# A change to a kernel

A Trainium2 kernel in raw Bass. Each change is traced through the code before it is run; then its result is given, and at the end why.

## The inputs

From the reference program:

~~~python
kernel_name = 'mk_sandwich_d1_jaxref_r8_d59c61'
~~~

The reference program's inputs, by name, type and shape:

~~~text
L0_attn_inputs: float32 [2, 1024, 128]
L0_attn_ln1_g: float32 [128]
L0_attn_ln1_b: float32 [128]
L0_attn_Wq: float32 [128, 16, 8]
L0_attn_Wk: float32 [128, 16, 8]
L0_attn_Wv: float32 [128, 16, 8]
L0_attn_Whq: float32 [16, 8, 32]
L0_attn_Whk: float32 [16, 8, 32]
L0_attn_Wo: float32 [16, 8, 128]
L0_attn_ln2_g: float32 [128]
L0_attn_ln2_b: float32 [128]
L0_attn_W1: float32 [128, 512]
L0_attn_b1: float32 [512]
L0_attn_W2: float32 [512, 128]
L0_attn_b2: float32 [128]
L0_ffn_ln1_w: float32 [4, 128]
L0_ffn_ln2_w: float32 [4, 128]
L0_ffn_wq: float32 [4, 128, 1024]
L0_ffn_wk: float32 [4, 128, 256]
L0_ffn_wv: float32 [4, 128, 256]
L0_ffn_wo: float32 [4, 1024, 128]
L0_ffn_wr: float32 [4, 128, 8]
L0_ffn_wg: float32 [4, 8, 128, 256]
L0_ffn_wu: float32 [4, 8, 128, 256]
L0_ffn_wd: float32 [4, 8, 256, 128]
~~~

## The kernel

This version passes the check below. Parts that the changes do not touch are left out, as marked.

~~~python
from contextlib import ExitStack
import numpy as np
import concourse.bass as bass
from concourse import mybir
F32 = mybir.dt.float32
F32R = mybir.dt.float32r
BF16 = mybir.dt.bfloat16
ALU = mybir.AluOpType
ACT = mybir.ActivationFunctionType
AX = mybir.AxisListType
P = 128
B, SEQ, D = 2, 1024, 128
TPB = SEQ // P
NT = B * TPB
H1, F1, NB, MLP = 16, 8, 32, 512
HG = 4
NG1 = H1 // HG
MCH = MLP // P
CLUSTER = 0.1
L, NH, NKV, HD, FF, E = 4, 16, 4, 64, 256, 8
GQ = NH // NKV
WE = 2 * FF + 2 * D
TRI = [t * (t + 1) // 2 for t in range(TPB + 1)]
NEG = -1.0e9
CH = 512
NCH = SEQ // CH
TPC = TPB // NCH
HEADS = NKV * B
ROW = [n // 2 % B for n in range(HEADS)]
GROUP = [n // 4 * 2 + n % 2 for n in range(HEADS)]
FIRST = [ROW.index(b) for b in range(B)]
LAST = [HEADS - 1 - ROW[::-1].index(b) for b in range(B)]
WG = GQ * HD + 2 * HD
def max_pieces(t):
    keys = (t + 1) * P
    return [(h, w, k0, min(k0 + CH, keys)) for k0 in range(0, keys, CH) for w in (max(1, CH // (keys - k0)),)
            for h in range(0, GQ, w)]
PIECES = [sum(len(max_pieces(i)) for i in range(t)) for t in range(TPB + 1)]
N_MAX2 = PIECES[TPB]
N_MAXED = N_MAX2 + 1
def chunk_maxima(n, c):
    return [("M", n, t, m) for t in range(c * TPC, (c + 1) * TPC) for m in range(len(max_pieces(t)))]
def projections(n, c):
    return [("P", n, c, u) for u in range(3)]
EARLY = projections(0, 0) + [("W", j) for j in range(TPB // 2)] + projections(0, 1) + chunk_maxima(0, 0) + [("J", 0, 0)]
MAIN = projections(1, 0) + chunk_maxima(0, 1) + [("J", 0, 1)] + projections(1, 1)
# ... lines 47 to 52 left out
N_PAIR = MAIN.index(("J", 0, 1)) + 1
BANK = {item: 6 + i % 2 for i, item in enumerate(EARLY)}
# ... lines 55 to 59 left out
UNITS = B * E * 4
EXPERTS = L * B * E
GATES = 4
NORMS = 4 * L
def unit(n):
    return n // UNITS, n // (UNITS // B) % B, n // 4 % E, n // 2 % 2, n % 2
STEPS = [(t, kt) for t in range(TPB) for kt in range(t + 1)]
# ... lines 67 to 69 left out
    for key, (_, after) in plan.items():
# ... lines 71 to 73 left out
    def passed(a, engine):
        return 0 if a[0] == engine or "land" in (a[0], engine) else handover + late * (a[0] == "tensor")
    def arrive(key):
        ready[key] = max([0] + [end[a] + passed(a, key[0]) for a in plan[key][1]])
    def start(key):
        if key[0] == "land":
            return ready[key]
        before = order["tensor"][-1][0] if order["tensor"] else "S"
        turn = key[0] == "tensor" and (key[1][0] in narrow) != (before in narrow)
        return max(ready[key], free.get(key[0], 0) + switch * turn)
# ... lines 84 to 92 left out
    def choice():
        if slack is None:
            return min(ready, key=lambda key: (start(key), priority.index(key[1][0])))
        first, engine = min((start(key), key[0]) for key in ready)
        near = [key for key in ready if key[0] == engine and start(key) <= first + slack.get(engine, 0)]
        return max(near, key=lambda key: chain[key] + first - start(key))
# ... lines 99 to 114 left out
    def stage(engine, name, cost, *after):
        plan[engine, name] = (cost, [a for a in after if a])
# ... lines 117 to 146 left out
CLUSTER_PREPARE = cluster_order(False, True)
CLUSTER_BOTH = cluster_order(True, True)
CLUSTER_ATTEND = cluster_order(True, False)
def network_order():
    plan, last = {}, {}
    def stage(engine, name, cost, *after):
        kind = engine, name[0]
        plan[engine, name] = (cost, [a for a in after if a] + ([last[kind]] if kind in last and engine != "land" else []))
        last[kind] = engine, name
    def ring(l, item):
        free = BEFORE[item]
        if free:
            return [reader(l, free)]
        q = 4 * l
        if BANK[item] >= 4:
            q, h = q + (BANK[item] < 6), BANK[item] % 2
            return [("scalar", ("Nh", q, h)), ("vector", ("Nl", q, h))]
        return [("vector", ("Hf", UNITS * l - 1))] if l else []
    def reader(l, item):
        return ("scalar" if item[0] in "JW" else "vector", (item[0], l, *item[1:]))
    def norm(q, b, ready, old, banks):
        for h in range(2):
            stage("scalar", ("Ns", q, h), 560, ready, ("tensor", ("T", q - 1, 1)) if q else None)
        stage("vector", ("Nv", q), 2400, ("scalar", ("Ns", q, 1)))
        stage("scalar", ("Nd", q), 1500, ("vector", ("Nv", q)))
        stage("vector", ("Nm", q), 2500, ("scalar", ("Nd", q)))
        for h in range(2):
            stage("tensor", ("T", q, h), 500, ("vector", ("Nm", q)), *banks[h])
            stage("scalar", ("Nh", q, h), 690, ("tensor", ("T", q, h)), *old)
            stage("vector", ("Nl", q, h), 740, ("scalar", ("Nh", q, h)))
    def experts_done(l, b):
        g = B * l + b
        for c in range(2):
            stage("scalar", ("Yc", g, c), 630, ("tensor", ("Y", (g * E + E - 1) * 4 + 2 * c + 1)), ("tensor", ("T", 4 * l + 2 + b, 1)))
            stage("tensor", ("Yt", g, c), 500, ("scalar", ("Yc", g, c)))
            stage("vector", ("Yx", g, c), 700, ("tensor", ("Yt", g, c)))
        stage("vector", ("Nc", 4 * (l + 1) + b), 1400, ("vector", ("Yx", g, 1)))
    def weights(l):
        stage("sync", ("Aw", l), 4500, ("vector", ("Nc", 4 * l - 1)) if l else None)
        stage("land", ("Aw", l), 2500, ("sync", ("Aw", l)))
        stage("scalar", ("Wa", l), 2200, ("land", ("Aw", l)), ("tensor", ("G", B * l - 1)) if l else None)
        stage("vector", ("Wb", l), 2600, ("scalar", ("Wa", l)))
# ... lines 189 to 232 left out
    def attended_step(l, g):
        def step(g):
            return (l, g // TRI[TPB], *STEPS[g % TRI[TPB]])
        _, n, t, kt = step(g)
        T = n * TPB + t
        def back(engine, what, k):
            return (engine, (what, *step(g - k))) if g >= k else None
        def tile(engine, what, k):
            return (engine, (what, l, *divmod(T - k, TPB))) if T >= k else None
        first = [("scalar", ("Si", UNITS * l - 1)), ("vector", ("Hf", UNITS * l - 1))] if l and g == 0 else []
# ... lines 243 to 258 left out
    def route(l, b):
        g, q = B * l + b, 4 * l + 2 + b
        stage("tensor", ("G", g), 3400, ("vector", ("Nl", q, 1)), *z_free(l, 5 * b + 2))
        stage("vector", ("Ga", g), 800, ("tensor", ("G", g)), ("gpsimd", ("A", l, HEADS - 1, NCH - 1, 2)))
        stage("scalar", ("Ge", g), 1500, ("vector", ("Ga", g)))
        stage("vector", ("Gb", g), 3600, ("scalar", ("Ge", g)), ("tensor", ("Gt", g - 1, 1)) if g else None)
        for h in range(2):
            stage("tensor", ("Gt", g, h), 500, ("vector", ("Gb", g)), *z_free(l, 5 * b + 3 + h))
            stage("scalar", ("Gc", g, h), 630, ("tensor", ("Gt", g, h)), ("land", ("Gd", g - 1)) if g else None)
        stage("sync", ("Gd", g), 600, ("scalar", ("Gc", g, 1)))
        stage("land", ("Gd", g), 3000, ("sync", ("Gd", g)))
    def z_free(l, z):
        if z < 2:
            return [("scalar", ("J", l, HEADS - 1, 1))]
        b, z = divmod(z - 2, 5)
        g, q = B * l + b, 4 * l + 2 + b
        return ([("scalar", ("Nh", q, z)), ("vector", ("Nl", q, z))] if z < 2 else [("vector", ("Ga", g))] if z == 2
                else [("scalar", ("Gc", g, z - 3))])
    def expert_weights(w):
        l, b = w // (B * E), w // E % B
        attended = ("tensor", ("S", l, HEADS - 1, TPB - 1, TPB - 1)) if w % (B * E) == 1 else None
        used = ("tensor", ("Y", 4 * w - 5)) if w > 1 else None
        if b:
            stage("sync", ("Er", w), 1050, ("land", ("Es", l * B * E + E - 1)), ("land", ("Es", l * B * E + E - 2)), used)
            stage("land", ("Er", w), 2500, ("sync", ("Er", w)))
            return
        past = (w - 2 if w % E > 1 else w - 2 - E) if w > 1 else None
        stage("sync", ("Ew", w), 1500, ("gpsimd", ("El", past)) if w > 1 else None, attended)
        stage("land", ("Ew", w), 2500, ("sync", ("Ew", w)))
        stage("scalar", ("Eh", w), 950, ("land", ("Ew", w)), used, ("land", ("Es", past)) if w > 1 else None, attended)
        stage("gpsimd", ("El", w), 2070, ("scalar", ("Eh", w)))
        stage("sync", ("Es", w), 900, ("gpsimd", ("El", w)))
        stage("land", ("Es", w), 2500, ("sync", ("Es", w)))
    def expert_unit(n):
        l, b, e, c, f = unit(n)
        w, k, g = n // 4, n // 2, B * l + b
        vacant = ("scalar", ("J", l, HEADS - 1, 1) if n % UNITS else ("S", l, HEADS - 1, TPB - 1, TPB - 1))
        start = [vacant, vacant] if n % UNITS < 2 else [("vector", ("Hw", n - 2)), ("vector", ("Hf", n - 2))]
        if f == 0:
            stage("sync", ("B", k), 400, ("land", ("Gd", g)), ("vector", ("Hw", 2 * k - 5)) if k > 2 else None)
            stage("land", ("B", k), 2900, ("sync", ("B", k)))
        split = ("land", ("Er", w)) if b else ("gpsimd", ("El", w))
        stage("tensor", ("Ug", n), 680, split, ("vector", ("Nl", 4 * l + 2 + b, c)), *start[:1], ("tensor", ("Uu", n - 1)) if n else None)
        stage("tensor", ("Uu", n), 680, ("tensor", ("Ug", n)), *start[1:])
        stage("scalar", ("Si", n), 610, ("tensor", ("Ug", n)))
        stage("vector", ("Hw", n), 690, ("scalar", ("Si", n)), ("land", ("B", k)), ("gpsimd", ("Hl", n - GATES)) if n >= GATES else None)
        stage("vector", ("Hf", n), 690, ("vector", ("Hw", n)), ("tensor", ("Uu", n)))
        stage("scalar", ("Hh", n), 630, ("vector", ("Hf", n)), ("tensor", ("Y", n - 3)) if n > 2 else None)
        stage("gpsimd", ("Hl", n), 1320, ("scalar", ("Hh", n)))
        bank = [("vector", ("O", l, HEADS - 1, TPB - 1))] if b == 0 else [("scalar", ("Gc", g, 1))]
        stage("tensor", ("Y", n), 650, ("gpsimd", ("Hl", n)), *(bank if e == 0 and f == 0 else []))
# ... lines 310 to 340 left out
NETWORK = network_order()
def ds(i, n=1):
    return bass.ds(i, n)
class Norm:
    def __init__(self, sem, name, kind, eps, src, out, turned=None):
        self.square = None
        self.kind, self.eps, self.src, self.out, self.turned = kind, eps, src, out, turned
        self.vec, self.act, self.ten = sem(name + "_vec"), sem(name + "_act"), sem(name + "_ten")
        self.centred = 6 if kind == "ln" else 0
        self.var_ready = self.centred + 5
        self.out_ready = self.centred + 10
        self.steps_vec = self.out_ready + (4 if turned else 0)
        self.steps_act = 5
        self.steps_ten = 4 if turned else 0
    def full(self, c):
        return self.out_ready + c + 1
def program(nc, x_in, ln1_g, ln1_b, Wq, Wk, Wv, Whq, Whk, Wo, ln2_g, ln2_b, W1, b1, W2, b2,
            f_ln1, f_ln2, wq, wk, wv, wo, wr, wg, wu, wd, cos_in, sin_in, out):
    with ExitStack() as ctx:
        def sem(name):
            return ctx.enter_context(nc.semaphore(name))
        def sb(name, shape, dt=F32, where=ctx):
            return where.enter_context(nc.sbuf_tensor(name, shape, dt))
        psA = ctx.enter_context(nc.psum_tensor("psA", [P, 6, 512], F32))
        psS, psM = psA[:, 0:4, :], psA[:, 4:6, :]
        psO = [ctx.enter_context(nc.psum_tensor(f"psO{i}", [P, 512], F32)) for i in range(2)]
# ... lines 367 to 370 left out
        normed = sb("normed", [P, NT, D])
# ... lines 372 to 393 left out
        first = ExitStack()
# ... lines 395 to 428 left out
        second = ExitStack()
        xh = sb("xh", [P, NT * P], F32R, where=second)
        xl = sb("xl", [P, NT * P], F32R, where=second)
# ... lines 432 to 436 left out
        cosT = sb("cosT", [P, SEQ], where=second)
        sinT = sb("sinT", [P, SEQ], where=second)
        maskq = sb("maskq", [P, P], BF16, where=second)
        maskk = sb("maskk", [P, P], BF16, where=second)
        ones64 = sb("ones64", [P, HD], where=second)
        def over(name, shape, dt, *others):
            below, above = ExitStack(), ExitStack()
            tile = sb(name, shape, dt, where=below)
            below.close()
            others = [sb(n, s, d, where=above) for n, s, d in others]
            above.close()
            sb(name + "_held", shape, dt, where=second)
            return [tile] + others
        qs2_0 = sb("qs2_0", [P, NCH, GQ, CH], F32R, where=second)
        qs2_1, hidh, hidl, est1 = over("qs2_1", [P, NCH, GQ, CH], F32R, ("hidh", [P, 3, 512], F32R), ("hidl", [P, 3, 512], F32R), ("est1", [P, WE], F32))
        qs2 = [qs2_0, qs2_1]
        ks = [sb(f"ks_{b}", [P, 2, SEQ], F32R, where=second) for b in range(B)]
        vv = [outer[:, :, :].rearrange("p t d -> p (t d)").rearrange("p (t n) -> p t n", t=TPB),
              sb("vv_1", [P, TPB, NKV * HD], where=second)]
        mxp = sb("mxp", [P, 2, GQ * TPC], where=second)
        mxq = sb("mxq", [P, NCH, GQ * TPC], where=second)
        mrow2 = [sb(f"mrow2_{c}", [GQ * TPC, P], F32R, where=second) for c in range(NCH)]
        prob, wst, wvst = over("prob", [P, 4, 512], F32, ("wst", [P, NKV, WG], F32), ("wvst", [P, NKV * HD], F32))
        psum_k = xw
        rden = sb("rden", [P, 256], where=second)
        att = sb("att", [P, 2, 256], where=second)
        wrs = sb("wrs", [P, E], where=second)
        wrp = sb("wrp", [P, 2, E], F32R, where=second)
        comb = sb("comb", [P, TPB, E], where=second)
        order = sb("order", [P, E], where=second)
        est = [sb("est0", [P, WE], where=second), est1]
        spread = sb("spread", [P, 3, 512], where=second)
        rab, tables = over("rab", [P, 2, 3, CH], F32, ("tables", [P, 2, TPB, 2, HD], F32))
        ra, rb = rab[:, 0, :, :], rab[:, 1, :, :]
        rbp, wrow, rt, r1 = over("rbp", [P, 3, CH], F32, ("wrow", [E, SEQ], F32), ("rt", [P, 6, TPB, E], F32), ("r1", [P, 4, TPB], F32))
        qs1_0, square2 = over("qs1_0", [P, NCH, GQ, CH], F32R, ("square2", [P, NT, D], F32))
        qs1_1, eh1, el1, gate = over("qs1_1", [P, NCH, GQ, CH], F32R, ("eh1", [P, WE], F32R), ("el1", [P, WE], F32R), ("gate", [P, GATES, 512], F32))
        qs1 = [qs1_0, qs1_1]
        eh = [sb("eh0", [P, WE], F32R, where=second), eh1]
        el = [sb("el0", [P, WE], F32R, where=second), el1]
        square2 = square2[:, :, :]
        nb = normed[:, 0:TPB, :]
        nbc = nb.rearrange("p t d -> p (t d)")
        qt = normed[:, TPB:NT, :].rearrange("p t d -> p (t d)").bitcast(F32R).rearrange("p (u n) -> p u n", u=2)
        second.close()
        routing = nc.dram_tensor("routing_weights", (L * B, E, SEQ), F32, kind="Internal").ap()
        halves = nc.dram_tensor("expert_weight_halves", (E, 2, P, WE), F32, kind="Internal").ap()
        kept = nc.dram_tensor("outer_kept", (P, NT * D), F32, kind="Internal").ap()
# ... lines 485 to 516 left out
        s_nt, s_nh, s_nl = sem("half_turned"), sem("x_high"), sem("x_low")
        s_rl, s_rv, s_re = sem("router_logits_in_psum"), sem("router_steps"), sem("router_exp")
        s_ct, s_cth, s_gd = sem("routing_weights_turned"), sem("routing_weights_copied"), sem("routing_weights_in_dram")
        s_qz = sem("q_stack2_zeroed")
        s_ew = [sem(f"expert_weights_loaded_{i}") for i in range(2)]
        s_wb = [sem(f"routing_weights_spread_{i}") for i in range(3)]
        s_eh, s_el = sem("expert_weights_high"), sem("expert_weights_low")
        s_es, s_er = ([sem(f"expert_weights_{what}_{i}") for i in range(2)] for what in ("kept", "loaded_again"))
        s_gg, s_gu, s_si, s_hf, s_hw, s_hh, s_hl = (sem("gate_in_psum"), sem("up_in_psum"), sem("silu"), sem("hidden_full"), sem("gate_weighted"),
                                              sem("hidden_high"), sem("hidden_low"))
        s_yd, s_yc, s_yt, s_yx = sem("down2_in_psum"), sem("experts_copied"), sem("experts_turned"), sem("experts_added")
        N_ROUTE = 19
        PV_FREE = 2 * TPB + 2
        N_CS2 = 8 + E + 5
        N_ATTN = HEADS * TRI[TPB]
        def half(t, b):
            return t[:, b * TPB:(b + 1) * TPB, :]
        def split(w):
            return w // (B * E) * E + w % E + 1
        def clips(q):
            return max(q - 1, 0)
        def norm_vector(v, n, run=0, gain=None, bias=None, start=()):
            for s, value in start:
                v.wait_ge(s, value)
            base, k = run * n.steps_vec, 0
            abase, tbase = run * n.steps_act, run * n.steps_ten
            def done(ins):
                nonlocal k
                k += 1
                ins.then_inc(n.vec, 1)
            def own():
                v.wait_ge(n.vec, base + k)
            x = n.src
            if n.kind == "ln":
                done(nc.vector.tensor_reduce(tot[:, :], n.src[:, :, :], AX.X, ALU.add))
                own()
                done(nc.vector.tensor_scalar(mean[:, :], tot[:, :], 1.0 / D, None, ALU.mult))
                own()
                for c in range(4):
                    ts = slice(4 * c, 4 * c + 4)
                    done(nc.vector.tensor_tensor(normed[:, ts, :], n.src[:, ts, :], mean[:, ts].unsqueeze(2).broadcast_to([P, 4, D]),
                                                 ALU.subtract))
                x = normed
            for c in range(4):
                v.wait_ge(n.act, abase + c + 1)
                done(nc.vector.tensor_reduce(vsum[:, 4 * c:4 * c + 4], n.square[:, 4 * c:4 * c + 4, :], AX.X, ALU.add))
            own()
            done(nc.vector.tensor_scalar(veps[:, :], vsum[:, :], 1.0 / D, n.eps, ALU.mult, ALU.add))
            v.wait_ge(n.act, abase + 5)
            done(nc.vector.reciprocal(rstd[:, :], std[:, :]))
            own()
            for c in range(4):
                ts = slice(4 * c, 4 * c + 4)
                done(nc.vector.tensor_tensor(n.out[:, ts, :], x[:, ts, :], rstd[:, ts].unsqueeze(2).broadcast_to([P, 4, D]), ALU.mult))
            def whole(c, dst):
                v.wait_ge(n.ten, tbase + c + 1)
                if bias is None:
                    done(nc.vector.tensor_scalar(dst, psM[:, c % 2, :], gain, None, ALU.mult))
                else:
                    done(nc.vector.tensor_scalar(dst, psM[:, c % 2, :], gain, bias, ALU.mult, ALU.add))
            if n.turned == "whole":
                for c in range(4):
                    whole(c, xT[:, c * 512:(c + 1) * 512])
        def norm_scalar(a, n, run=0, start=()):
            base, vbase = run * n.steps_act, run * n.steps_vec
            x = n.src
            for s, value in start:
                a.wait_ge(s, value)
            for c in range(4):
                if n.kind == "ln":
                    a.wait_ge(n.vec, vbase + n.centred - 3 + c)
                    x = normed
                nc.scalar.activation(n.square[:, 4 * c:4 * c + 4, :], x[:, 4 * c:4 * c + 4, :], ACT.Square).then_inc(n.act, 1)
            a.wait_ge(n.vec, vbase + n.var_ready)
            nc.scalar.activation(std[:, :], veps[:, :], ACT.Sqrt).then_inc(n.act, 1)
        def norm_tensor(t, n, run=0):
            vbase = run * n.steps_vec
            for c in range(4):
                t.wait_ge(n.vec, vbase + n.out_ready - 3 + c)
                if c >= 2:
                    t.wait_ge(n.vec, vbase + n.full(c - 2))
                for i in range(4):
                    ins = nc.tensor.transpose(psM[:, c % 2, i * P:(i + 1) * P], normed[:, 4 * c + i, :], ident[:, :])
                ins.then_inc(n.ten, 1)
        def z_bank(z):
            return 4 + z % 2
        def expert_bank(b, c):
            return (6 if b == 0 else 4) + c
        def turned_bank(q, h):
            return banks[z_bank(5 * (q % 2) + h) if q // 2 % 2 else expert_bank(q % 2, h)]
        block = ctx.enter_context(nc.Block())
        @block.sync
        def _(sp):
# ... lines 610 to 636 left out
            for i, table in enumerate((cos_in, sin_in)):
                for j in range(2):
                    sp.dma_start(tables[:, i, :, j, :], table.rearrange("(t p) f -> p t f", p=P)).then_inc(s_c2l, 16)
            sp.dma_start(kept, outer[:, :, :].rearrange("p t d -> p (t d)")).then_inc(s_ksp, 16)
            for what, *i in NETWORK["sync"]:
                if what == "Aw":
                    l = i[0]
                    if l:
                        sp.wait_ge(s_nc, clips(4 * l - 1))
                    sp.dma_start(wst[:, :, 0:GQ * HD], wq[l].rearrange("d (g n) -> d g n", g=NKV)).then_inc(s_aw, 16)
                    for j in range(2):
                        k0 = (GQ + j) * HD
                        sp.dma_start(wst[:, :, k0:k0 + HD], wk[l].rearrange("d (g n) -> d g n", g=NKV)).then_inc(s_aw, 16)
                    sp.dma_start(wvst[:, :], wv[l]).then_inc(s_aw, 16)
                    for q in range(2):
                        for h in range(2):
                            sp.dma_start(wos[q * HD:(q + 1) * HD, :, h, :],
                                         wo[l].rearrange("(g q h r) d -> q h r g d", q=2, h=2, r=HD)[q, h]).then_inc(s_aw, 16)
                    sp.dma_start(wrs[:, :], wr[l]).then_inc(s_aw, 16)
                elif what == "Ew":
                    w = i[0]
                    l, e = w // (B * E), w % E
                    if w > 1:
                        sp.wait_ge(s_el, split(w) - 2)
                    if e == 1:
                        sp.wait_ge(s_qk, (l + 1) * N_ATTN)
                    sp.dma_start(est[e % 2][:, 0:FF], wg[l, e]).then_inc(s_ew[e % 2], 16)
                    sp.dma_start(est[e % 2][:, FF:2 * FF], wu[l, e]).then_inc(s_ew[e % 2], 16)
                    sp.dma_start(est[e % 2][:, 2 * FF:WE].rearrange("p (f d) -> p f d", f=2), wd[l, e].rearrange("(f p) d -> p f d", p=P)).then_inc(s_ew[e % 2], 16)
                elif what == "Es":
                    w = i[0]
                    sp.wait_ge(s_el, split(w))
                    sp.dma_start(halves[w % E, 0], eh[w % 2][:, :].bitcast(F32)).then_inc(s_es[w % 2], 16)
                    sp.dma_start(halves[w % E, 1], el[w % 2][:, :].bitcast(F32)).then_inc(s_es[w % 2], 16)
                elif what == "Er":
                    w = i[0]
                    sp.wait_ge(s_yd, 4 * (w - 1))
                    for k in range(2):
                        sp.wait_ge(s_es[k], 32 * (E // 2) * (w // (B * E) + 1))
                    sp.dma_start(eh[w % 2][:, :].bitcast(F32), halves[w % E, 0]).then_inc(s_er[w % 2], 16)
                    sp.dma_start(el[w % 2][:, :].bitcast(F32), halves[w % E, 1]).then_inc(s_er[w % 2], 16)
                elif what == "Gd":
                    g = i[0]
                    sp.wait_ge(s_cth, 2 * g + 2)
                    sp.dma_start(routing[g], wrow[:, :]).then_inc(s_gd, 16)
                elif what == "B":
                    k = i[0]
                    l, b, e, c, _ = unit(2 * k)
                    sp.wait_ge(s_gd, 16 * (B * l + b + 1))
                    if k > 2:
                        sp.wait_ge(s_hw, 2 * (k - 2))
                    sp.dma_start(spread[:, k % 3, :], routing[B * l + b, e:e + 1, c * CH:(c + 1) * CH].broadcast_to([P, CH])).then_inc(s_wb[k % 3], 16)
                else:
                    l, n, c, *part = i
                    b, u = n % 2, (l * HEADS + n) * NCH + c
                    if what == "R":
# ... lines 693 to 696 left out
                        for k in range(4):
                            to, of = k * 32, (k ^ 1) * 32
                            sp.dma_start(rbp[to:to + 32, :, :], rb[of:of + 32, :, :]).then_inc(s_rot, 16)
                    elif what == "Q" and part[0] == 0:
                        if l and n == 1:
                            sp.wait_ge(s_yd, UNITS * l)
                        sp.wait_ge(s_hi, 4 * u + 2)
                        for e in range(2):
                            for r in range(2):
                                sp.dma_start(qs1[b][r * HD:(r + 1) * HD, c, e:GQ:2, :].bitcast(F32),
                                             qt[e * HD:(e + 1) * HD, :, :].bitcast(F32)).then_inc(s_dup, 16)
                    elif what == "Q":
                        sp.wait_ge(s_lo, 2 * u + 2)
                        sp.dma_start(qs2[b][HD:P, c, 0:GQ:2, :].bitcast(F32), qs2[b][0:HD, c, 1:GQ:2, :].bitcast(F32)).then_inc(s_dup, 16)
                    elif what == "J":
                        sp.wait_ge(s_mc, u + 1)
                        if l and n == 1:
                            sp.wait_ge(s_qz, NCH * (l - 1) + c + 1)
                        sp.dma_start(qs2[b][0:1, c, :, :].bitcast(F32).rearrange("a h (t n) -> a (h t) n", t=TPC),
                                     mrow2[c][:, :].bitcast(F32)).then_inc(s_rw[c], 16)
            sp.wait_ge(s_nc, clips(NORMS - 1))
            sp.dma_start(outer[:, :, :].rearrange("p t d -> p (t d)"), kept).then_inc(s_x, 16)
            sp.wait_ge(s_r2, 1)
            sp.dma_start(out.rearrange("b (t p) d -> p (b t) d", p=P), outer[:, :, :]).then_inc(s_out, 16)
            sp.wait_ge(s_out, 16)
        N_GAIN = 16 * (4 + 3)
        N_W1 = 16 * (2 * L + 2 + MCH + 2 * H1)
        N_AW = 16 * 9
# ... lines 725 to 812 left out
        def _(a):
# ... lines 814 to 883 left out
            for what, *i in NETWORK["scalar"]:
# ... lines 885 to 924 left out
                elif what == "S":
# ... lines 926 to 930 left out
                    a.wait_ge(s_su, n_ex + 1)
                    act(prob[:, k % 4, :], psS[:, k % 2, :], ACT.Exp, scale=float(HD) ** -0.5).then_inc(s_ex, 1)
                elif what == "J":
                    l, n, c = i
                    u = (l * HEADS + n) * NCH + c
                    a.wait_ge(s_jt, u + 1)
                    if u > 1:
                        a.wait_ge(s_rw[c], 16 * (l * HEADS + n))
                    act(mrow2[c][:, :], banks[BANK["J", n, c]][0:GQ * TPC, 0:P], ACT.Copy, scale=-1.0).then_inc(s_mc, 1)
                elif what == "H":
                    l, n, c, w = i
                    it, b = l * HEADS + n, n % 2
                    u, cs = it * NCH + c, slice(c * CH, (c + 1) * CH)
                    if n >= 2:
                        a.wait_ge(s_qk, (it - 2) * TRI[TPB] + (TRI[TPC] if w < 2 and c == 0 else TRI[TPB]))
                    a.wait_ge(s_ad, 3 * u + w + 1)
                    if w < 2:
# ... lines 948 to 950 left out
                    else:
                        act(ks[b][0:HD, 0, cs], ra[0:HD, 2, :], ACT.Copy).then_inc(s_hi, 1)
                        act(ks[b][HD:P, 1, cs], ra[HD:P, 2, :], ACT.Copy).then_inc(s_hi, 1)
                elif what == "Ge":
                    g = i[0]
                    a.wait_ge(s_rv, N_ROUTE * g + 3)
                    act(rt[:, 0, :, :], rt[:, 0, :, :], ACT.Exp).then_inc(s_re, 1)
                elif what == "Gc":
                    g, h = i
                    a.wait_ge(s_ct, 2 * g + h + 1)
                    if g:
                        a.wait_ge(s_gd, 16 * g)
                    act(wrow[:, h * CH:(h + 1) * CH], banks[z_bank(5 * (g % B) + 3 + h)][0:E, :], ACT.Copy).then_inc(s_cth, 1)
                elif what == "Eh":
                    w = i[0]
                    a.wait_ge(s_ew[w % 2], 48 * ((split(w) + 1) // 2))
                    if w > 1:
                        a.wait_ge(s_yd, 4 * (w - 1))
                        a.wait_ge(s_es[w % 2], 32 * ((split(w) - 1) // 2))
                    if w % E == 1:
                        a.wait_ge(s_qk, (w // (B * E) + 1) * N_ATTN)
                    act(eh[w % 2][:, :], est[w % 2][:, :], ACT.Copy).then_inc(s_eh, 1)
                elif what == "Si":
                    n = i[0]
                    a.wait_ge(s_gg, n + 1)
                    act(banks[2 * n % 4], banks[2 * n % 4], ACT.Silu).then_inc(s_si, 1)
                elif what == "Hh":
                    n = i[0]
                    a.wait_ge(s_hf, n + 1)
                    if n > 2:
                        a.wait_ge(s_yd, n - 2)
                    act(hidh[:, n % 3, :], gate[:, n % GATES, :], ACT.Copy).then_inc(s_hh, 1)
                elif what == "Yc":
                    g, c = i
                    a.wait_ge(s_yd, (g * E + E - 1) * 4 + 2 * c + 2)
                    a.wait_ge(s_nt, 2 * (4 * (g // B) + 2 + g % B) + 2)
                    act(nbc[:, c * CH:(c + 1) * CH], banks[expert_bank(g % B, c)], ACT.Copy).then_inc(s_yc, 1)
            norm_scalar(a, n7, 0)
        @block.tensor
        def _(t_):
            mm = nc.tensor.matmul
            t_.sem_inc(s_tt1, 3)
# ... lines 993 to 998 left out
            for T in range(NT):
# ... lines 1000 to 1002 left out
                mm(psS[:, T % 4, 0:3 * P], xT[:, T * P:(T + 1) * P], w_qkv[:, :, :].rearrange("p a n -> p (a n)"),
                   start=True, stop=True).then_inc(s_qkv, 1)
            for n in range(8):
                side, c = n // 4, n % 4
# ... lines 1007 to 1013 left out
            for u in range(2 * NT):
                side, T = u // NT, u % NT
                t_.wait_ge(s_turn_sb, side * 4 + T // 4 + 1)
                if u >= 2:
                    t_.wait_ge(s_sma, 2 * (u - 2) + 2)
                mm(psO[u % 2][:, :], (turned, xT)[side][:, T * P:(T + 1) * P], bd[:, side, :], start=True, stop=True).then_inc(s_lg, 1)
            def heads(order, g, b, g_next, b_next):
                it, it_next = g * B + b, g_next * B + b_next
# ... lines 1022 to 1092 left out
            for c in range(4):
                t_.wait_ge(s_a1s, c + 1)
                for i in range(4):
                    T = 4 * c + i
# ... lines 1097 to 1099 left out
            def up1(c):
                t_.wait_ge(n2.vec, n2.full(c))
                for m in range(MCH):
                    n = c * MCH + m
                    if n >= 4:
                        t_.wait_ge(s_re1, n - 3)
                    mm(psS[:, n % 4, :], w_up[:, m * P:(m + 1) * P], xT[:, c * 512:(c + 1) * 512],
                       start=True, stop=True).then_inc(s_up1, 1)
# ... lines 1108 to 1162 left out
            def project(l, n, c, w):
                g, b = GROUP[n], ROW[n]
                xs = slice(b * SEQ + c * CH, b * SEQ + (c + 1) * CH)
                ws = slice(w * P, (w + 1) * P)
                t_.wait_ge(s_wsl, 3 * l + 3)
                t_.wait_ge(s_nl, 2 * (4 * l + b) + c + 1)
                vacant(l, ("P", n, c, w))
                dst = banks[BANK["P", n, c, w]]
                mm(dst, wah[:, g, ws], xh[:, xs], start=True, stop=False)
                mm(dst, wal[:, g, ws], xh[:, xs], start=False, stop=False)
                mm(dst, wah[:, g, ws], xl[:, xs], start=False, stop=True).then_inc(s_pj, 1)
            def project_values(l, j):
                t_.wait_ge(s_wsl, 3 * l + 3)
                t_.wait_ge(s_nl, 2 * (4 * l + j // 4) + 2)
                vacant(l, ("W", j))
                for k in range(2):
                    ts = slice((2 * j + k) * P, (2 * j + k + 1) * P)
                    dst = banks[BANK["W", j]][:, k * NKV * HD:(k + 1) * NKV * HD]
                    mm(dst, xh[:, ts], wvh[:, :], start=True, stop=False)
                    mm(dst, xh[:, ts], wvl[:, :], start=False, stop=False)
                    ins = mm(dst, xl[:, ts], wvh[:, :], start=False, stop=True)
                ins.then_inc(s_vp, 1)
# ... lines 1185 to 1203 left out
            def turn_maximum(l, n, c):
                t_.wait_ge(s_mr, (l * HEADS + n) * N_MAXED + (PIECES[TPC], N_MAXED)[c])
                vacant(l, ("J", n, c))
                nc.tensor.transpose(banks[BANK["J", n, c]][0:GQ * TPC, 0:P], mxq[:, c, :], ident[:, :]).then_inc(s_jt, 1)
            def scores2(l, n, t, kt):
                it, b = l * HEADS + n, n % 2
# ... lines 1210 to 1223 left out
            def values(l, n, t, kt):
                it, g, b = l * HEADS + n, GROUP[n], ROW[n]
                i = TRI[t] + kt
                if n in FIRST and t == 0:
                    t_.wait_ge(s_vs, NT // 2 * l + 4 * b + 4)
                t_.wait_ge(s_ex, it * TRI[TPB] + i + 5)
                if kt == 0:
                    t_.wait_ge(s_wx, it * TPB + t + 1)
                for q in range(2):
                    ins = mm(psO[t % 2][q * HD:(q + 1) * HD, 0:256], vv[b][:, kt, g * HD:(g + 1) * HD], prob[:, i % 4, q * 256:(q + 1) * 256],
                             start=(kt == 0), stop=(kt == t))
                ins.then_inc(s_pv, 1)
            def denominator(l, n, t):
                it = l * HEADS + n
                total = prob[:, 0, :] if t == 0 else psum_k[:, t % 2, :]
                if t != 0:
                    t_.wait_ge(s_su, it * TRI[TPB] + TRI[t] + t + 5)
                else:
                    t_.wait_ge(s_ex, it * TRI[TPB] + 5)
                    t_.wait_ge(s_wx, it * TPB + 1)
                for q in range(2):
                    ins = mm(psO[t % 2][q * HD:(q + 1) * HD, 256:512], ones64[:, :], total[:, q * 256:(q + 1) * 256],
                             start=True, stop=True)
                ins.then_inc(s_dn, 1)
            def out_projection(l, n, t):
                t_.wait_ge(s_at, (l * HEADS + n) * TPB + t + 2)
                for i in range(2):
                    ins = mm(psO[t % 2][:, 0:D], att[:, t % 2, i * P:(i + 1) * P],
                             wos[:, GROUP[n], i, :], start=(i == 0), stop=(i == 1))
                ins.then_inc(s_wo, 1)
            def expand(dst, w, w0, cs):
                mm(dst, eh[w % 2][:, w0:w0 + P], xh[:, cs], start=True, stop=False)
                mm(dst, eh[w % 2][:, w0:w0 + P], xl[:, cs], start=False, stop=False)
                return mm(dst, el[w % 2][:, w0:w0 + P], xh[:, cs], start=False, stop=True)
            def gate2(n):
                l, b, e, c, f = unit(n)
                if b:
                    t_.wait_ge(s_er[n // 4 % 2], 32 * ((split(n // 4) + 1) // 2))
                else:
                    t_.wait_ge(s_el, split(n // 4))
                t_.wait_ge(s_nl, 2 * (4 * l + 2 + b) + c + 1)
                if n % UNITS > 1:
                    t_.wait_ge(s_hw, n - 1)
                elif n % UNITS == 1:
                    t_.wait_ge(s_mc, (l + 1) * HEADS * NCH)
                else:
                    t_.wait_ge(s_ex, (l + 1) * N_ATTN + 4)
                cs = slice(b * SEQ + c * CH, b * SEQ + (c + 1) * CH)
                expand(banks[2 * n % 4], n // 4, f * P, cs).then_inc(s_gg, 1)
            def up2(n):
                l, b, e, c, f = unit(n)
                if n % UNITS > 1:
                    t_.wait_ge(s_hf, n - 1)
                cs = slice(b * SEQ + c * CH, b * SEQ + (c + 1) * CH)
                expand(banks[(2 * n + 1) % 4], n // 4, FF + f * P, cs).then_inc(s_gu, 1)
            def down2(n):
                l, b, e, c, f = unit(n)
                w, w0 = n // 4, 2 * FF + f * D
                t_.wait_ge(s_hl, n + 1)
                first, final = e == 0 and f == 0, e == E - 1 and f == 1
                if first and b == 0:
                    t_.wait_ge(s_wx, (l + 1) * HEADS * TPB + 2)
                elif first:
                    t_.wait_ge(s_cth, 2 * (B * l + b) + 2)
                dst = banks[expert_bank(b, c)]
                mm(dst, eh[w % 2][:, w0:w0 + D], hidh[:, n % 3, :], start=first, stop=False)
                mm(dst, el[w % 2][:, w0:w0 + D], hidh[:, n % 3, :], start=False, stop=False)
                mm(dst, eh[w % 2][:, w0:w0 + D], hidl[:, n % 3, :], start=False, stop=final).then_inc(s_yd, 1)
            t_.wait_ge(s_tbs, 2)
            for what, *i in NETWORK["tensor"]:
                if what == "T":
                    q, h = i
                    l, b = q // 4, q % 2
                    t_.wait_ge(s_nm, 2 * q + h + 1)
# ... lines 1298 to 1301 left out
                    for k in range(4):
                        ins = nc.tensor.transpose(turned_bank(q, h)[:, k * P:(k + 1) * P], nb[:, 4 * h + k, :], ident[:, :])
                    ins.then_inc(s_nt, 1)
                elif what == "W":
                    project_values(*i)
# ... lines 1307 to 1368 left out
            def off(u):
                dst = (qb, kb)[u // NT][:, u % NT, :].rearrange("p (h n) -> p h n", h=H1)
                lg = psO[u % 2][:, :].rearrange("p (h n) -> p h n", h=H1)
                v.wait_ge(s_lg, u + 1)
                vec.tensor_reduce(smm[:, u % 2, :], lg, AX.X, ALU.max).then_inc(s_sma, 1)
                v.wait_ge(s_sma, 2 * u + 1)
                vec.tensor_tensor(dst, lg, smm[:, u % 2, :].unsqueeze(2).broadcast_to([P, H1, NB]), ALU.subtract).then_inc(s_sma, 1)
# ... lines 1376 to 1461 left out
            def normalise(it, t):
                v.wait_ge(s_dn, it * TPB + t + 3)
                if t == 0:
                    v.wait_ge(s_pv, it * TRI[TPB] + 5)
                v.wait_ge(s_at, it * TPB + t + 1)
                vec.reciprocal(rden[:, :], psO[t % 2][:, 256:512]).then_inc(s_rd, 1)
                v.wait_ge(s_rd, it * TPB + t + 1)
                vec.tensor_tensor(att[:, t % 2, :], psO[t % 2][:, 0:256], rden[:, :], ALU.mult).then_inc(s_at, 1)
            def rope(l, n, c, w):
                u, cs = (l * HEADS + n) * NCH + c, slice(c * CH, (c + 1) * CH)
                v.wait_ge(s_pj, 3 * u + w + 1)
                if u:
                    if w < 2:
                        v.wait_ge(s_lo, 2 * (u - 1) + w + 1)
                    else:
                        v.wait_ge(s_kl, u)
                bank = banks[BANK["P", n, c, w]]
                vec.tensor_tensor(rb[:, w, :], bank, sinT[:, cs], ALU.mult).then_inc(s_rp, 1)
                vec.tensor_tensor(ra[:, w, :], bank, cosT[:, cs], ALU.mult).then_inc(s_rp, 1)
            def maximum(l, n, t, m):
                it, c, (h, w, k0, k1) = l * HEADS + n, t // TPC, max_pieces(t)[m]
                if m == 0 and t % TPC == 0:
                    if it:
                        v.wait_ge(s_jt, (it - 1) * NCH + c + 1)
                    if c:
                        v.wait_ge(s_mr, it * N_MAXED + PIECES[TPC])
                v.wait_ge(s_ms, it * N_MAX2 + PIECES[t] + m + 1)
                dst = (mxp[:, k0 // CH, :] if c else mxq[:, 0, :]).rearrange("p (h t) -> p h t", t=TPC)[:, h:h + w, t % TPC]
                bank = banks[BANK["M", n, t, m]][:, 0:w * (k1 - k0)].rearrange("p (h n) -> p h n", h=w)
                vec.tensor_reduce(dst, bank, AX.X, ALU.max).then_inc(s_mr, 1)
# ... lines 1492 to 1494 left out
                def each(x):
                    return r1[:, x, :].unsqueeze(2).broadcast_to([P, TPB, E])
# ... lines 1497 to 1636 left out
_INS = ["L0_attn_inputs", "L0_attn_ln1_g", "L0_attn_ln1_b", "L0_attn_Wq", "L0_attn_Wk", "L0_attn_Wv", "L0_attn_Whq",
# ... lines 1638 to 1640 left out
def rope_tables():
    inv = (1.0 / np.float32(10000.0) ** (np.arange(0, HD, 2, dtype=np.float32) / np.float32(HD))).astype(np.float32)
    f = np.arange(SEQ, dtype=np.float32)[:, None] * inv
    c, s = np.cos(f).astype(np.float32), np.sin(f).astype(np.float32)
    return np.concatenate([c, c], 1), np.concatenate([-s, s], 1)
def kernel(**inputs):
# ... lines 1647 to 1651 left out
    for name, a in [(n, inputs[n]) for n in _INS] + [("rope_cos", cos), ("rope_sin", sin)]:
        a = np.ascontiguousarray(a)
        arrays[f"in_{name}"] = a
        args.append(nc.dram_tensor(f"in_{name}", a.shape, mybir.dt.from_np(a.dtype), kind="ExternalInput").ap())
    args.append(nc.dram_tensor("out_0", (B, SEQ, D), F32, kind="ExternalOutput").ap())
# ... lines 1657 to 1660 left out
~~~

## The check

Each version is built for the chip and then run in the instruction-level simulator with its race detector on. The run must end, and the outputs must be finite and agree with the reference within bounds. A version can fail by a data race, a semaphore race, a deadlock, NaN or inf, wrong values, a read of memory that it has not written, or a refusal by the build. The simulator fills memory that was never written with NaN and refuses most reads of bytes that still belong to an earlier tile.

## Change 1, to the kernel above

~~~diff
--- before.py
+++ after.py
@@ -177,7 +177,8 @@
     def experts_done(l, b):
         g = B * l + b
         for c in range(2):
-            stage("scalar", ("Yc", g, c), 630, ("tensor", ("Y", (g * E + E - 1) * 4 + 2 * c + 1)), ("tensor", ("T", 4 * l + 2 + b, 1)))
+            stage("scalar", ("Yc", g, c), 630, ("tensor", ("Y", (g * E + E - 1) * 4 + 2 * c + 1)), ("tensor", ("T", min(4 * l + 3 + b, NORMS - 1), 1)),
+                  ("tensor", ("Yt", g - 1, c)) if g else None)
             stage("tensor", ("Yt", g, c), 500, ("scalar", ("Yc", g, c)))
             stage("vector", ("Yx", g, c), 700, ("tensor", ("Yt", g, c)))
         stage("vector", ("Nc", 4 * (l + 1) + b), 1400, ("vector", ("Yx", g, 1)))
@@ -275,20 +276,22 @@
         return ([("scalar", ("Nh", q, z)), ("vector", ("Nl", q, z))] if z < 2 else [("vector", ("Ga", g))] if z == 2
                 else [("scalar", ("Gc", g, z - 3))])
     def expert_weights(w):
-        l, b = w // (B * E), w // E % B
+        l, b, e = w // (B * E), w // E % B, w % E
         attended = ("tensor", ("S", l, HEADS - 1, TPB - 1, TPB - 1)) if w % (B * E) == 1 else None
-        used = ("tensor", ("Y", 4 * w - 5)) if w > 1 else None
         if b:
-            stage("sync", ("Er", w), 1050, ("land", ("Es", l * B * E + E - 1)), ("land", ("Es", l * B * E + E - 2)), used)
-            stage("land", ("Er", w), 2500, ("sync", ("Er", w)))
+            used = ("tensor", ("Y", 4 * (w - 3) + 3)) if e > 2 else ("tensor", ("Y", 4 * (w - 3) + 3)) if e else ("gpsimd", ("El", w - 1))
+            stage("sync", ("Er", w), 1050, ("land", ("Es", w - E)), ("land", ("Es", w - 3)) if e in (1, 2) else None, used)
+            stage("land", ("Er", w), 4500, ("sync", ("Er", w)))
             return
-        past = (w - 2 if w % E > 1 else w - 2 - E) if w > 1 else None
-        stage("sync", ("Ew", w), 1500, ("gpsimd", ("El", past)) if w > 1 else None, attended)
+        past = (w - 2 if e > 1 else w - 2 - E) if w > 1 else None
+        staged = ("tensor", ("Y", 4 * (w - 2) + 3)) if e == 0 and l else ("gpsimd", ("El", past)) if w > 1 else None
+        used = ("tensor", ("Y", 4 * (w - 2 + (e == 0)) + 3)) if w > 1 else None
+        stage("sync", ("Ew", w), 1500, staged, attended)
         stage("land", ("Ew", w), 2500, ("sync", ("Ew", w)))
         stage("scalar", ("Eh", w), 950, ("land", ("Ew", w)), used, ("land", ("Es", past)) if w > 1 else None, attended)
         stage("gpsimd", ("El", w), 2070, ("scalar", ("Eh", w)))
         stage("sync", ("Es", w), 900, ("gpsimd", ("El", w)))
-        stage("land", ("Es", w), 2500, ("sync", ("Es", w)))
+        stage("land", ("Es", w), 4500, ("sync", ("Es", w)))
     def expert_unit(n):
         l, b, e, c, f = unit(n)
         w, k, g = n // 4, n // 2, B * l + b
@@ -440,15 +443,20 @@
         maskk = sb("maskk", [P, P], BF16, where=second)
         ones64 = sb("ones64", [P, HD], where=second)
         def over(name, shape, dt, *others):
-            below, above = ExitStack(), ExitStack()
+            below, above, tiles = ExitStack(), [], []
             tile = sb(name, shape, dt, where=below)
             below.close()
-            others = [sb(n, s, d, where=above) for n, s, d in others]
-            above.close()
+            for entry in others:
+                above.append(ExitStack())
+                for n, s, d in entry:
+                    above[-1].close()
+                    tiles.append(sb(n, s, d, where=above[-1]))
+            for stack in reversed(above):
+                stack.close()
             sb(name + "_held", shape, dt, where=second)
-            return [tile] + others
+            return [tile] + tiles
         qs2_0 = sb("qs2_0", [P, NCH, GQ, CH], F32R, where=second)
-        qs2_1, hidh, hidl, est1 = over("qs2_1", [P, NCH, GQ, CH], F32R, ("hidh", [P, 3, 512], F32R), ("hidl", [P, 3, 512], F32R), ("est1", [P, WE], F32))
+        qs2_1, hidh, hidl, est1, eh2 = over("qs2_1", [P, NCH, GQ, CH], F32R, [("hidh", [P, 3, 512], F32R)], [("hidl", [P, 3, 512], F32R)], [("est1", [P, WE], F32), ("eh2", [P, WE], F32R)])
         qs2 = [qs2_0, qs2_1]
         ks = [sb(f"ks_{b}", [P, 2, SEQ], F32R, where=second) for b in range(B)]
         vv = [outer[:, :, :].rearrange("p t d -> p (t d)").rearrange("p (t n) -> p t n", t=TPB),
@@ -456,7 +464,7 @@
         mxp = sb("mxp", [P, 2, GQ * TPC], where=second)
         mxq = sb("mxq", [P, NCH, GQ * TPC], where=second)
         mrow2 = [sb(f"mrow2_{c}", [GQ * TPC, P], F32R, where=second) for c in range(NCH)]
-        prob, wst, wvst = over("prob", [P, 4, 512], F32, ("wst", [P, NKV, WG], F32), ("wvst", [P, NKV * HD], F32))
+        prob, wst, wvst = over("prob", [P, 4, 512], F32, [("wst", [P, NKV, WG], F32)], [("wvst", [P, NKV * HD], F32)])
         psum_k = xw
         rden = sb("rden", [P, 256], where=second)
         att = sb("att", [P, 2, 256], where=second)
@@ -464,16 +472,17 @@
         wrp = sb("wrp", [P, 2, E], F32R, where=second)
         comb = sb("comb", [P, TPB, E], where=second)
         order = sb("order", [P, E], where=second)
-        est = [sb("est0", [P, WE], where=second), est1]
+        est0, el2 = over("est0", [P, WE], F32, [("el2", [P, WE], F32R)])
+        est = [est0, est1]
         spread = sb("spread", [P, 3, 512], where=second)
-        rab, tables = over("rab", [P, 2, 3, CH], F32, ("tables", [P, 2, TPB, 2, HD], F32))
+        rab, tables = over("rab", [P, 2, 3, CH], F32, [("tables", [P, 2, TPB, 2, HD], F32)])
         ra, rb = rab[:, 0, :, :], rab[:, 1, :, :]
-        rbp, wrow, rt, r1 = over("rbp", [P, 3, CH], F32, ("wrow", [E, SEQ], F32), ("rt", [P, 6, TPB, E], F32), ("r1", [P, 4, TPB], F32))
-        qs1_0, square2 = over("qs1_0", [P, NCH, GQ, CH], F32R, ("square2", [P, NT, D], F32))
-        qs1_1, eh1, el1, gate = over("qs1_1", [P, NCH, GQ, CH], F32R, ("eh1", [P, WE], F32R), ("el1", [P, WE], F32R), ("gate", [P, GATES, 512], F32))
+        rbp, wrow, rt, r1 = over("rbp", [P, 3, CH], F32, [("wrow", [E, SEQ], F32)], [("rt", [P, 6, TPB, E], F32)], [("r1", [P, 4, TPB], F32)])
+        qs1_0, square2 = over("qs1_0", [P, NCH, GQ, CH], F32R, [("square2", [P, NT, D], F32)])
+        qs1_1, eh1, el1, gate = over("qs1_1", [P, NCH, GQ, CH], F32R, [("eh1", [P, WE], F32R)], [("el1", [P, WE], F32R)], [("gate", [P, GATES, 512], F32)])
         qs1 = [qs1_0, qs1_1]
-        eh = [sb("eh0", [P, WE], F32R, where=second), eh1]
-        el = [sb("el0", [P, WE], F32R, where=second), el1]
+        eh = [sb("eh0", [P, WE], F32R, where=second), eh1, eh2]
+        el = [sb("el0", [P, WE], F32R, where=second), el1, el2]
         square2 = square2[:, :, :]
         nb = normed[:, 0:TPB, :]
         nbc = nb.rearrange("p t d -> p (t d)")
@@ -521,7 +530,7 @@
         s_ew = [sem(f"expert_weights_loaded_{i}") for i in range(2)]
         s_wb = [sem(f"routing_weights_spread_{i}") for i in range(3)]
         s_eh, s_el = sem("expert_weights_high"), sem("expert_weights_low")
-        s_es, s_er = ([sem(f"expert_weights_{what}_{i}") for i in range(2)] for what in ("kept", "loaded_again"))
+        s_es, s_er = ([sem(f"expert_weights_{what}_{i}") for i in range(k)] for what, k in (("kept", 2), ("loaded_again", 3)))
         s_gg, s_gu, s_si, s_hf, s_hw, s_hh, s_hl = (sem("gate_in_psum"), sem("up_in_psum"), sem("silu"), sem("hidden_full"), sem("gate_weighted"),
                                               sem("hidden_high"), sem("hidden_low"))
         s_yd, s_yc, s_yt, s_yx = sem("down2_in_psum"), sem("experts_copied"), sem("experts_turned"), sem("experts_added")
@@ -533,6 +542,10 @@
             return t[:, b * TPB:(b + 1) * TPB, :]
         def split(w):
             return w // (B * E) * E + w % E + 1
+        def held(w):
+            return (w % E + 2) % 3 if w // E % B else w % 2
+        def reloads(w):
+            return sum(held(v) == held(w) and v // E % B for v in range(w + 1))
         def clips(q):
             return max(q - 1, 0)
         def norm_vector(v, n, run=0, gain=None, bias=None, start=()):
@@ -656,7 +669,9 @@
                 elif what == "Ew":
                     w = i[0]
                     l, e = w // (B * E), w % E
-                    if w > 1:
+                    if e == 0 and l:
+                        sp.wait_ge(s_yd, 4 * (w - 1))
+                    elif w > 1:
                         sp.wait_ge(s_el, split(w) - 2)
                     if e == 1:
                         sp.wait_ge(s_qk, (l + 1) * N_ATTN)
@@ -670,11 +685,15 @@
                     sp.dma_start(halves[w % E, 1], el[w % 2][:, :].bitcast(F32)).then_inc(s_es[w % 2], 16)
                 elif what == "Er":
                     w = i[0]
-                    sp.wait_ge(s_yd, 4 * (w - 1))
-                    for k in range(2):
-                        sp.wait_ge(s_es[k], 32 * (E // 2) * (w // (B * E) + 1))
-                    sp.dma_start(eh[w % 2][:, :].bitcast(F32), halves[w % E, 0]).then_inc(s_er[w % 2], 16)
-                    sp.dma_start(el[w % 2][:, :].bitcast(F32), halves[w % E, 1]).then_inc(s_er[w % 2], 16)
+                    l, e = w // (B * E), w % E
+                    if e:
+                        sp.wait_ge(s_yd, 4 * (w - 2))
+                        sp.wait_ge(s_es[(w - 3) % 2], 32 * ((split(w - 3) + 1) // 2 if e < 3 else (split(w) + 1) // 2))
+                    else:
+                        sp.wait_ge(s_el, split(w - 1))
+                    sp.wait_ge(s_es[w % 2], 32 * ((split(w) + 1) // 2))
+                    sp.dma_start(eh[held(w)][:, :].bitcast(F32), halves[e, 0]).then_inc(s_er[held(w)], 16)
+                    sp.dma_start(el[held(w)][:, :].bitcast(F32), halves[e, 1]).then_inc(s_er[held(w)], 16)
                 elif what == "Gd":
                     g = i[0]
                     sp.wait_ge(s_cth, 2 * g + 2)
@@ -965,7 +984,7 @@
                     w = i[0]
                     a.wait_ge(s_ew[w % 2], 48 * ((split(w) + 1) // 2))
                     if w > 1:
-                        a.wait_ge(s_yd, 4 * (w - 1))
+                        a.wait_ge(s_yd, 4 * (w - 1 + (w % E == 0)))
                         a.wait_ge(s_es[w % 2], 32 * ((split(w) - 1) // 2))
                     if w % E == 1:
                         a.wait_ge(s_qk, (w // (B * E) + 1) * N_ATTN)
@@ -983,7 +1002,9 @@
                 elif what == "Yc":
                     g, c = i
                     a.wait_ge(s_yd, (g * E + E - 1) * 4 + 2 * c + 2)
-                    a.wait_ge(s_nt, 2 * (4 * (g // B) + 2 + g % B) + 2)
+                    a.wait_ge(s_nt, 2 * min(4 * (g // B) + 3 + g % B, NORMS - 1) + 2)
+                    if g:
+                        a.wait_ge(s_yt, 2 * (g - 1) + c + 1)
                     act(nbc[:, c * CH:(c + 1) * CH], banks[expert_bank(g % B, c)], ACT.Copy).then_inc(s_yc, 1)
             norm_scalar(a, n7, 0)
         @block.tensor
@@ -1252,13 +1273,13 @@
                              wos[:, GROUP[n], i, :], start=(i == 0), stop=(i == 1))
                 ins.then_inc(s_wo, 1)
             def expand(dst, w, w0, cs):
-                mm(dst, eh[w % 2][:, w0:w0 + P], xh[:, cs], start=True, stop=False)
-                mm(dst, eh[w % 2][:, w0:w0 + P], xl[:, cs], start=False, stop=False)
-                return mm(dst, el[w % 2][:, w0:w0 + P], xh[:, cs], start=False, stop=True)
+                mm(dst, eh[held(w)][:, w0:w0 + P], xh[:, cs], start=True, stop=False)
+                mm(dst, eh[held(w)][:, w0:w0 + P], xl[:, cs], start=False, stop=False)
+                return mm(dst, el[held(w)][:, w0:w0 + P], xh[:, cs], start=False, stop=True)
             def gate2(n):
                 l, b, e, c, f = unit(n)
                 if b:
-                    t_.wait_ge(s_er[n // 4 % 2], 32 * ((split(n // 4) + 1) // 2))
+                    t_.wait_ge(s_er[held(n // 4)], 32 * reloads(n // 4))
                 else:
                     t_.wait_ge(s_el, split(n // 4))
                 t_.wait_ge(s_nl, 2 * (4 * l + 2 + b) + c + 1)
@@ -1286,9 +1307,9 @@
                 elif first:
                     t_.wait_ge(s_cth, 2 * (B * l + b) + 2)
                 dst = banks[expert_bank(b, c)]
-                mm(dst, eh[w % 2][:, w0:w0 + D], hidh[:, n % 3, :], start=first, stop=False)
-                mm(dst, el[w % 2][:, w0:w0 + D], hidh[:, n % 3, :], start=False, stop=False)
-                mm(dst, eh[w % 2][:, w0:w0 + D], hidl[:, n % 3, :], start=False, stop=final).then_inc(s_yd, 1)
+                mm(dst, eh[held(w)][:, w0:w0 + D], hidh[:, n % 3, :], start=first, stop=False)
+                mm(dst, el[held(w)][:, w0:w0 + D], hidh[:, n % 3, :], start=False, stop=False)
+                mm(dst, eh[held(w)][:, w0:w0 + D], hidl[:, n % 3, :], start=False, stop=final).then_inc(s_yd, 1)
             t_.wait_ge(s_tbs, 2)
             for what, *i in NETWORK["tensor"]:
                 if what == "T":
~~~

### Trace

1. Hunks in order.
- `experts_done`: plan edges of `Yc`, now `T` of norm `min(4l+3+b, 15)` and `Yt` of g-1.
- `expert_weights`: plan edges and costs for `Er`, `Ew`, `Eh`, `Es`.
- `over`: each argument becomes a list whose members reuse one place. `eh2` is listed with `est1`; `el2` is laid over `est0`. The other calls get one-member lists.
- `eh`, `el`: three slots. `s_er`: three semaphores.
- `held`, `reloads`: new helpers for slot and count.
- sync `Ew`: at e=0, l>0 it waits on `s_yd`. sync `Er`: new waits, slot `held(w)`.
- scalar `Eh`: `s_yd` value at e=0. scalar `Yc`: `s_nt` value, new `s_yt` wait.
- tensor `expand`, `gate2`, `down2`: slot `held(w)`, `s_er[held]`.

2. Allocation. For `[("est1"...), ("eh2"...)]` the loop runs `above[-1].close()` before each `sb`, so est1 is released and eh2 takes its address. The closed stack is on top each time, and the final loop closes in reverse, so release stays last-in first-out. Does it fit below `qs2_1_held`? qs2_1 is 2*4*512*4 = 16384 bytes; hidh 6144 + hidl 6144 + 3072 = 15360. It fits. el2 is 3072 over est0's 3072. So eh2 has est1's bytes and el2 has est0's bytes. One-member lists give the old layout: prob 8192 against 6144 + 1024; qs1_1 16384 against 3072 + 3072 + 8192. No growth.

3. Slots. With e = w % 8, `held` for b=0 is w%2. For b=1 it is (e+2)%3: w=8→2, 9→0, 10→1, 11→2, 12→0, 13→1, 14→2, 15→0. `Eh`, `El` and `Es` run only for b=0, so their `w % 2` agrees with `held`.

4. Er w=8 writes eh2 (est1) and el2 (est0). Are the staging readers finished? `sp.wait_ge(s_el, split(w - 1))` = split(7) = 8. The plan puts El after Eh, so the eighth El, the last reader of est1, follows Eh 7, and also El 6/Eh 6, the last of est0. The data source: `s_es[0]` ≥ 32*((1+1)//2) = 32, Es 0 complete. Can 32 be made up of Es 0 and Es 2 parts? Es 2 needs El 2, hence Eh 2, which waits `s_es[0]` ≥ 32*((3-1)//2) = 32. Increments of one parity are therefore ordered. Closed.

5. Er w=9 writes slot 0, last used by w=6. `s_yd` ≥ 4*7 = 28 covers weights 0..6. Es 6 still reads eh[0]: `s_es[6%2]` ≥ 32*((7+1)//2) = 128, the fourth even Es. Source halves[1]: `s_es[1]` ≥ 32. Er w=10, slot 1, last w=7: `s_yd` ≥ 32, `s_es[1]` ≥ 32*(9//2) = 128, `s_es[0]` ≥ 64 for halves[2]. Both close.

6. Er w=11, slot 2, last w=8: `s_yd` ≥ 36 covers 0..8; `s_es[0]` ≥ 64 and `s_es[1]` ≥ 64, the latter being Es 3. Er w=12, slot 0, last w=9: 40 covers it. Er w=15, slot 0, last w=12: `s_yd` ≥ 52; `s_es[1]` ≥ 32*((8+1)//2) = 128. Each wait reaches exactly the previous user of the slot.

7. Reload counts. `s_er[0]` gets 32 each from w=9, 12, 15, 25, 28, 31; `reloads` gives 1, 2, 3, 4, 5, 6. Slot 2: w=8, 11, 14, 24 give 1, 2, 3, 4. Can w=12's increments help meet w=9's wait? Er 12 waits `s_yd` ≥ 40, which follows gate2 of w=9. Er 25 waits ≥ 92, after w=15's gate. The Trainium skill warns in its DMA page that two DMAs sharing a semaphore may mix their counts; here the wait takes the full 32 of both and the next pair starts later. Closed.

8. Next layer, w=16. Ew 16 rewrites est0 = el2, last read by w=14's matmuls: `s_yd` ≥ 4*15 = 60 covers 0..14. The dropped `s_el` wait is implied, since sync waited `s_el` ≥ 8 in Er 8. Eh 16 writes eh0, last read by w=15, which is now slot 0: the wait is 4*(16-1+1) = 64. El 16 follows Eh 16, so el0 is covered. Eh 17 writes eh1, last read by w=13; `s_yd` ≥ 64 covers it. Ew 17 writes est1 = eh2 after `s_qk`, once the next attention is complete and w=14 is long past. Es 16 overwrites halves[0] after El 16, hence after Y 63 and all reloads. Closed for `s_es` too: split(24) = 9 gives 160 = 128 + 32.

9. eh2 against qs2_1 in the next layer's attention. eh2 occupies bytes 12288..15360, in chunk c=1. Its last reads are w=14's, before Y 63, while hidl (6144..12288) also lies partly in chunk 1 and is read until Y 63. An ordering that protects hidl from whole-chunk writes protects eh2. The lines that write qs2 in L are left out; sync's `Q` shows `s_yd` ≥ UNITS*l at n=1.

10. `Yc` and nbc. Yc(g=0) waits `s_nt` ≥ 2*3+2 = 8, norm 3. Yc(g=1) waits 2*4+2 = 10, norm 4 of the next layer. Can norm 4 need Yc(g=1)? Nc 4 follows Yx(0,1), the experts of row 0; T 4 writes banks 6 and 7 by `expert_bank(0,h)`, while row 1's experts hold 4 and 5. nb holds norm 4 until T 4, so Yc(1) writes nbc after it. Norm 5 depends on Nc 5, after Yx(1,1), and comes later. No cycle is visible. Last layer: min(16, 15) and min(15, 15) give 32 = 2*16, which is reached.

11. `s_yt` ≥ 2*(g-1)+c+1: g=1, c=0 gives 1; g=7, c=1 gives 14. This matches one increment per (g, c), and Yt(g-1,c) depends only on Yc(g-1,c). The planned edge and the runtime wait agree.

12. Do runtime waits match plan edges, so that the orders cannot deadlock? Er e>0: `Y` index 4*(w-3)+3 gives `s_yd` 4*(w-2), same. Er 0: El w-1, same. Ew 16: index 59 gives 60. Eh 16: index 63 gives 64. For e≥3 the extra `s_es` wait is already met. The edge to a next-layer `T` may point to a stage entered later; how `planned` treats that is left out. The printed dependency graph has no cycle there.

13. Operands: eh2 and el2 are F32R like the old slots, filled through `.bitcast(F32)` DMAs of [128, 768] from halves. The first read of slot 2 is w=8's gate, behind `s_er[2]` ≥ 32. No unwritten read.

14. Weighing: no fault found. The riskiest access is Er 8's write over est0 and est1, closed by `s_el` ≥ split(w-1); next is Eh 16 over slot 0, closed by the raised `s_yd` of 64. The remaining risk is in the unprinted planner and the norm-4 dependency. The forecast is a pass.

Verdict before the run: it passes the check (chance of passing: 80 in 100).

### Result

The version passed the check. It also gave the right result on a Trainium2 chip.

## Why change 1 passed

A near version failed with a data race:

~~~text
RaceCondition: Single-core race (core 0)
WRITE(normed) without proper synchronization with prior op READ(normed) which is PE instruction #13987, but this WRITE is only synchronized with PE instructions through #13986.
Prior Instruction I-36835 :  PE Matmult wait:S[experts_copied]>=13 out=[dt.float32@psO0_set:[[512, 128], [1, 128]]] in=[dt.float32@ident_set:[[128, 128], [1, 128]], dt.float32@normed_set:[[2048, 128], [1, 128]]] start_tensor_calc=True stop_tensor_calc=True is_transpose=True tile_size=(128, 128) tile_position=(0, 0) 
[cut]
~~~

From that version to this one:

~~~diff
--- before.py
+++ after.py
@@ -178,5 +178,6 @@
         g = B * l + b
         for c in range(2):
-            stage("scalar", ("Yc", g, c), 630, ("tensor", ("Y", (g * E + E - 1) * 4 + 2 * c + 1)), ("tensor", ("T", min(4 * l + 3 + b, NORMS - 1), 1)))
+            stage("scalar", ("Yc", g, c), 630, ("tensor", ("Y", (g * E + E - 1) * 4 + 2 * c + 1)), ("tensor", ("T", min(4 * l + 3 + b, NORMS - 1), 1)),
+                  ("tensor", ("Yt", g - 1, c)) if g else None)
             stage("tensor", ("Yt", g, c), 500, ("scalar", ("Yc", g, c)))
             stage("vector", ("Yx", g, c), 700, ("tensor", ("Yt", g, c)))
@@ -1003,4 +1004,6 @@
                     a.wait_ge(s_yd, (g * E + E - 1) * 4 + 2 * c + 2)
                     a.wait_ge(s_nt, 2 * min(4 * (g // B) + 3 + g % B, NORMS - 1) + 2)
+                    if g:
+                        a.wait_ge(s_yt, 2 * (g - 1) + c + 1)
                     act(nbc[:, c * CH:(c + 1) * CH], banks[expert_bank(g % B, c)], ACT.Copy).then_inc(s_yc, 1)
             norm_scalar(a, n7, 0)
~~~

`nbc` is one region shared by both rows' expert outputs: `Yc` (g,c) writes chunk c, `Yt` (g,c) reads it. Chunk c therefore may not be rewritten until `Yt` (g-1,c) has completed.

For most g the norm wait gives this indirectly: Yc 1 waits for T 4, which follows Nc 4, hence Yx (0,1) and both Yt of g=0. At the end the clamp breaks the pattern. g=6 gives min(15, 15) and g=7 gives min(16, 15), so both wait for `s_nt` ≥ 32, and T 15 implies nothing about Yt 6. There is no norm 16.

The line that holds it is `a.wait_ge(s_yt, 2 * (g - 1) + c + 1)`: 13 at (7,0), 14 at (7,1).

The near version lacks that wait and the plan edge. Its message names a transpose waiting for `experts_copied` ≥ 13, which is 2*6+0+1, so Yt (6,0) reading `normed`. The unnamed write is likely Yc (7,0). That write also waits for `s_yd` ≥ 254. Being synchronised only through PE #13986, it likely met a queue order with Y 253 just ahead of Yt (6,0).

The rule comes from the message and code: an overwrite by another engine needs a wait that covers the last read. In the kernel before the change, likely the queue order put Yt 6 before the Y awaited; that order is not printed.

The trace in hindsight. The forecast was right. Steps 10 and 11 touch the deciding place, but neither says that Yc 7 overwrites what Yt 6 reads, nor that T 15 fails to order them at g=7. Step 11 checks only that the count is reachable and that the planned edge and the runtime wait agree; step 14 ranks other accesses as riskiest.

Step 11 is false in "Yt(g-1,c) depends only on Yc(g-1,c)": `stage` also adds the previous `Yt` through `last[kind]`.

Slots, reload counts and the values 128, 60, 64 and 160 recount correctly. Step 9 rested on left-out L lines, step 12 on the left-out planner; the passing runs settle both doubts for this program.

To carry over. When a wait on a later stage stands in for "the last reader is done", test it at the final index, especially where `min` clamps two users to one stage, and look for a direct wait on the reader.
